# A change to a kernel

A Trainium2 kernel in raw Bass. Each change is traced through the code before it is run; then its result is given, and at the end why.

## The inputs

From the reference program:

~~~python
kernel_name = 'mk_adaln_ffn_d4_seqx_r4_2518c5'
~~~

The reference program's inputs, by name, type and shape:

~~~text
x: float32 [4, 512, 512]
fside_BxSxS_0: float32 [4, 512, 512]
cond_512: float32 [4, 128]
L0_cond_w: float32 [512]
L0_cond_u: float32 [512]
L0_ffn_w1: float32 [2048, 512]
L0_ffn_b1: float32 [2048]
L0_ffn_ln_g: float32 [2048]
L0_ffn_ln_b: float32 [2048]
L0_ffn_w2: float32 [512, 2048]
L0_ffn_b2: float32 [512]
L1_cond_w: float32 [512]
L1_cond_u: float32 [512]
L1_ffn_w_up: float32 [1024, 512]
L1_ffn_w_down: float32 [512, 1024]
L2_cond_w: float32 [512]
L2_cond_u: float32 [512]
L2_ffn_W_gate: float32 [8, 512]
L2_ffn_w_gate_proj: float32 [8, 512, 256]
L2_ffn_w_up_proj: float32 [8, 512, 256]
L2_ffn_w_down_proj: float32 [8, 256, 512]
L3_cond_w: float32 [512]
L3_cond_u: float32 [512]
L3_ffn_SU_ug: float32 [512]
L3_ffn_SU_dp: float32 [2048]
L3_ffn_Wscale_ug: float32 [4096]
L3_ffn_Wscale_dp: float32 [512]
L3_ffn_W_up: float32 [2048, 512]
L3_ffn_W_gate: float32 [2048, 512]
L3_ffn_W_down: float32 [512, 2048]
~~~

## The kernel

This version passes the check below. Parts that the changes do not touch are left out, as marked.

~~~python
from contextlib import ExitStack
import concourse.bass as bass
from concourse import mybir
F32 = mybir.dt.float32
F32R = mybir.dt.float32r
BF16 = mybir.dt.bfloat16
F16 = mybir.dt.float16
U32 = mybir.dt.uint32
ALU = mybir.AluOpType
ACT = mybir.ActivationFunctionType
AXIS = mybir.AxisListType
ds = bass.ds
P = 128
LAYERS = 4
BATCH, TIME, CH = 4, 512, 512
TOK = BATCH * TIME
CT = CH // P
TILES = TOK // P
TPB = TIME // P
UNITS = CT * BATCH
# ... lines 21 to 46 left out
    def at(self, i):
        return self.sem, self.start + (i + 1) * self.step
# ... lines 49 to 51 left out
class Core:
# ... lines 53 to 65 left out
    def queue_event(self, name, slots):
        return [Sem(self.ctx.enter_context(self.nc.semaphore(f"{name}{k}")), 16) for k in range(slots)]
    def dma_event(self, name, slots=2):
# ... lines 69 to 144 left out
class DownTransform:
    def __init__(self, core, scope, src, dst, h, bank, name):
        self.core, self.src, self.dst, self.h, self.bank, self.name = core, src, dst, h, bank, name
# ... lines 148 to 152 left out
    def E(self, name):
        return self.e.setdefault(name, self.core.event(f"{self.name}_{name}"))
# ... lines 155 to 158 left out
    def high(self, eng, i, p):
# ... lines 160 to 163 left out
        eng.activation(self.hi[p][:, :], self.a[p], ACT.Copy).then_inc(*self.E("hi").inc)
# ... lines 165 to 173 left out
    def evacuate(self, eng, i, p):
# ... lines 175 to 177 left out
        eng.activation(self.out[p][:, :], self.bank[:, :], ACT.Copy).then_inc(*self.E("out").inc)
# ... lines 179 to 184 left out
class WholeTransform:
# ... lines 186 to 199 left out
    def evacuate(self, eng, i, p):
# ... lines 201 to 203 left out
        eng.activation(self.out[p][:, :], self.bank[:, :], ACT.Copy).then_inc(*self.out_done.inc)
# ... lines 205 to 212 left out
        self.c, self.parts, self.raw, self.slots = c, parts, raw, len(raw)
# ... lines 214 to 227 left out
class Wkv:
    def __init__(self, core, scope, c, d, out, layer, slots, gate=None, preloads=(), banks=(),
                 first=0, count=UNITS, tiles=None):
        self.preloads, self.layer, self.c, self.banks = preloads, layer, c, banks
        self.core, self.slots, self.gate, self.count = core, slots, gate, count
        of_units = lambda t: t[:, first * TIME:(first + count) * TIME]
        self.d, self.out = {k: of_units(d[k]) for k in ("fside", "ek", "ekv")}, of_units(out)
        of_layer = lambda t: t[:, layer * UNITS + first:layer * UNITS + first + count]
        self.tag = f"wkv{layer}_{first}_"
# ... lines 237 to 245 left out
    def E(self, name):
        return self.e.setdefault(name, self.core.event(self.tag + name))
# ... lines 248 to 411 left out
        eng.activation(r0, fd, ACT.Ln, bias=self.c["tiny"][:, :]).then_inc(*self.E("ln").inc)
    def take_num(self, eng, i, p):
        eng.wait_ge(*self.E("num").at(i))
        eng.activation(self.fn[p][:, :], self.banks[-1][:, :], ACT.Copy).then_inc(*self.E("num_out").inc)
# ... lines 416 to 418 left out
        eng.activation(r0, r0, ACT.Exp, scale=-1.0).then_inc(*self.E("recip").inc)
# ... lines 420 to 433 left out
    def gated(self, eng, i, p):
        fn = self.fn[p][:, :]
        eng.wait_ge(*self.E("ratio").at(i))
        eng.tensor_tensor(fn, self.gate[:, ds(i * TIME, TIME)], fn, ALU.mult).then_inc(*self.E("gated").inc)
    def store(self, eng, i, p):
        eng.wait_ge(*self.E("ratio" if self.gate is None else "gated").at(i))
# ... lines 440 to 445 left out
def front(core, c, d, z_out, down_mid):
# ... lines 447 to 449 left out
    E = lambda n: e.setdefault(n, core.event(f"front_{n}"))
# ... lines 451 to 454 left out
    with ExitStack() as s:
        gate = core.sb(s, "gate", [P, CT * TOK], F32)
        sums_of_wkv = [core.banks(s, f"front_wkv{k}", [P, TIME]) for k in range(2)]
        w = Wkv(core, s, c, d, z_out, 0, SLOTS, gate, banks=sums_of_wkv)
# ... lines 459 to 478 left out
        def _(eng):
# ... lines 480 to 486 left out
            for j in range(UNITS + 4):
                for i in due(j, 0, UNITS):
# ... lines 489 to 493 left out
                for i in due(j, 0, UNITS):
# ... lines 495 to 497 left out
                for i in due(j, 1, UNITS):
                    w.store_ek(eng, i, i % w.slots)
                for i in due(j, 2, UNITS):
                    dt.store(eng, i, i % 2)
                for i in due(j, 4, UNITS):
# ... lines 503 to 506 left out
        def _(eng):
# ... lines 508 to 516 left out
            for j in range(UNITS + 1):
                if j == w1_scale:
                    total(0)
                for i in due(j, 1, UNITS):
                    w.den_on_tensor(eng, i, i % w.slots)
                for i in due(j, 1, UNITS):
                    w.num_on_tensor(eng, i, i % w.slots)
                for i in due(j, 1, UNITS):
# ... lines 525 to 527 left out
        def _(eng):
            def gates(slabs):
                for k in slabs:
                    eng.wait_ge(*x_in.at(k))
                    eng.activation(gate[:, k * TOK:(k + 1) * TOK], c["x"][:, k, :], ACT.Sigmoid).then_inc(*gate_done.inc)
# ... lines 533 to 542 left out
            for j in range(UNITS + 1):
                for i in due(j, 0, UNITS):
# ... lines 545 to 551 left out
                for i in due(j, 1, UNITS):
                    dt.evacuate(eng, i, i % 2)
                for i in due(j, 1, UNITS):
# ... lines 555 to 558 left out
        def _(eng):
# ... lines 560 to 580 left out
            for j in range(UNITS + 2):
# ... lines 582 to 586 left out
                for i in due(j, 0, UNITS):
                    w.cap(eng, i, i % w.slots)
                for i in due(j, 1, UNITS):
                    w.scan_n(eng, i, i % w.slots)
                for i in due(j, 0, UNITS):
# ... lines 592 to 594 left out
                for i in due(j, 0, UNITS):
                    w.scan_d(eng, i, i % w.slots)
                if j == UNITS:
                    add_up(1)
                for i in due(j, 2, UNITS):
# ... lines 600 to 606 left out
    def E(name):
        return e.setdefault(name, core.event(f"l0_{name}"))
# ... lines 609 to 945 left out
def layer1(core, c, d, ratio, wkv_out, down_mid, down_full, load_up):
    nc = core.nc
    e = {}
    def E(name):
        return e.setdefault(name, core.event(f"l1_{name}"))
    OT = FF1 // P
    r_in = core.dma_event("l1_ratio_loaded")
    with ExitStack() as s:
        pair = lambda n, w, dt=F32: core.pair(s, f"l1_{n}_", [P, w], dt)
        col = lambda n: core.pair(s, f"l1_{n}_", [P, 1], F32)
        rt, gate, zh, zl = pair("rt", CH), pair("gate", CH), pair("zh", CH, F32R), pair("zl", CH, F32R)
        z = gate
# ... lines 958 to 1091 left out
        def _(eng):
            def split_z(i, p):
# ... lines 1094 to 1097 left out
                eng.activation(zh[p][:, :], z[p][:, :], ACT.Copy).then_inc(*E("zh").inc)
# ... lines 1099 to 1117 left out
            def split_h(i, p):
# ... lines 1119 to 1123 left out
                eng.activation(hh[p][:, :], sums[p][:, :], ACT.Copy).then_inc(*E("hh").inc)
# ... lines 1125 to 1135 left out
            def gate_row(i, p):
                if i >= 2:
                    eng.wait_ge(*E("zl").at(i - 2))
                eng.activation(t3(gate[p][:, :]), x_tile(i), ACT.Sigmoid).then_inc(*E("gate").inc)
# ... lines 1140 to 1180 left out
        def _(eng):
            def gated(i, p):
# ... lines 1183 to 1185 left out
                eng.wait_ge(*E("gate").at(i))
                eng.tensor_tensor(z[p][:, :], gate[p][:, :], rt[p][:, :], ALU.mult).then_inc(*E("z").inc)
            def sums_and_differences(i, p):
# ... lines 1189 to 1191 left out
                first, second = h[p][:, 0:FF1 // 2], h[p][:, FF1 // 2:]
                eng.tensor_tensor(sums[p][:, 0:FF1 // 2], first, second, ALU.add).then_inc(*E("sum").inc)
                eng.tensor_tensor(sums[p][:, FF1 // 2:], first, second, ALU.subtract).then_inc(*E("difference").inc)
# ... lines 1195 to 1292 left out
class LayerInput:
    def __init__(self, core, scope, c, d, ratio, banks, spare):
        self.core, self.c, self.d, self.ratio = core, c, d, ratio
# ... lines 1296 to 1304 left out
        own = [[core.sb(scope, f"in3_part{k}_{t}", [P, CH], F32)[:, :] for t in range(TPB)] for k in range(2)]
        lent = [[spare[k][:, t * CH:(t + 1) * CH].bitcast(F32) for t in range(TPB)] for k in range(2)]
        self.parts = [own, lent]
        self.diag = [[core.sb(scope, f"in3_diag{k}_{t}", [P, P], F32) for t in range(TPB)] for k in range(2)]
        self.gathered = core.queue_event("in3_gathered", 2 * TPB)
    def E(self, name):
        return self.e.setdefault(name, self.core.event(f"in3_{name}"))
# ... lines 1312 to 1319 left out
    def load_ratio(self, eng, i):
        ratio = self.ratio.rearrange("p (k t) -> p k t", k=CT)
        if i >= 1:
            eng.wait_ge(*self.gathered[(i - 1) % 2 * TPB + TPB - 1].at((i - 1) // 2 * 2 + 1))
        eng.dma_start(self.high(i).bitcast(F32), ratio[:, :, i * TIME:(i + 1) * TIME]).then_inc(*self.ratio_in[i].inc)
    def gather(self, eng, i):
        for t in range(TPB):
            if i >= 2:
                eng.wait_ge(*self.E("cols_of_y").at(CT * (i - 2) + CT - 1))
            for k in range(2):
                at = bass.IndirectOffsetOnAxis(ap=self.c["moe_source"][k][:, i * TPB + t:i * TPB + t + 1], axis=0)
                eng.indirect_dma_start(self.parts[i % 2][k][t], None, self.d["expert_out"], at).then_inc(*self.gathered[i % 2 * TPB + t].inc)
    def diagonals(self, eng, i):
        if i >= 1:
            eng.wait_ge(*self.E("cols_of_y").at(CT * (i - 1) + CT - 1))
        for t in range(TPB):
            for k in range(2):
                weight = self.c["moe_weight"][:, i * TPB + t, k:k + 1]
                last = eng.tensor_scalar(self.diag[k][t][:, :], self.c["ident"][:, :], weight, None, ALU.mult)
        last.then_inc(*self.E("diag").inc)
    def cols_of_y(self, eng, i):
        eng.wait_ge(*self.E("diag").at(i))
        for t in range(TPB):
            eng.wait_ge(*self.gathered[i % 2 * TPB + t].at(i // 2 * 2 + 1))
            for o in range(CT):
# ... lines 1345 to 1347 left out
                if t == TPB - 1:
# ... lines 1349 to 1361 left out
    def gate(self, eng, n):
        eng.wait_ge(*self.E("x").at(n))
        if n >= CT:
            eng.wait_ge(*self.E("z_low").at(n - CT))
        eng.activation(self.g[n % CT][:, :], self.x(n), ACT.Sigmoid).then_inc(*self.E("gate").inc)
    def z_high(self, eng, n):
        eng.wait_ge(*self.E("z").at(n))
        eng.activation(self.high(n // CT)[:, n % CT, :], self.g[n % CT][:, :], ACT.Copy).then_inc(*self.E("z_high").inc)
    def gate_and_round(self, eng, i):
        n = CT * i
        self.gate(eng, n)
        for k in range(CT):
            if k + 1 < CT:
                self.gate(eng, n + k + 1)
            self.z_high(eng, n + k)
    def round_transformed(self, eng, i):
        for j in range(CT):
            eng.wait_ge(*self.E("fwht").at(CT * i + j))
            eng.activation(self.high(i)[:, j, :], self.banks[:, j, :], ACT.Copy).then_inc(*self.E("high").inc)
# ... lines 1381 to 1384 left out
        eng.tensor_tensor(self.x(n), self.x(n), self.banks[:, n % CT, :], ALU.add).then_inc(*self.E("x").inc)
    def z(self, eng, n):
        k, g = n % CT, self.g[n % CT][:, :]
        if n == 0:
            eng.wait_ge(*self.const_in.at(0))
        if k == 0:
            eng.wait_ge(*self.ratio_in[n // CT].at(0))
        eng.wait_ge(*self.E("gate").at(n))
        ratio = self.high(n // CT)[:, k, :].bitcast(F32)
        eng.scalar_tensor_tensor(g, g, self.su[:, k:k + 1], ratio, ALU.mult, ALU.mult).then_inc(*self.E("z").inc)
    def z_low(self, eng, n):
        k, g = n % CT, self.g[n % CT][:, :]
        eng.wait_ge(*self.E("z_high").at(n))
        eng.tensor_tensor(self.low(n // CT)[:, k, :], g, self.high(n // CT)[:, k, :].bitcast(F32), ALU.subtract).then_inc(*self.E("z_low").inc)
    def gated(self, eng, i):
        n = CT * i
        self.residual(eng, n)
        self.residual(eng, n + 1)
        self.z(eng, n)
        self.residual(eng, n + 2)
        self.z(eng, n + 1)
        self.z_low(eng, n)
        self.residual(eng, n + 3)
        self.z(eng, n + 2)
        self.z_low(eng, n + 1)
        self.z(eng, n + 3)
        self.z_low(eng, n + 2)
        self.z_low(eng, n + 3)
    def low_transformed(self, eng, i):
        for j in range(CT):
            eng.wait_ge(*self.E("high").at(CT * i + j))
            eng.tensor_tensor(self.low(i)[:, j, :], self.banks[:, j, :], self.high(i)[:, j, :].bitcast(F32), ALU.subtract).then_inc(*self.E("low").inc)
def experts(core, c, d, ratio, ratio3, up_front, up_in):
    nc = core.nc
# ... lines 1419 to 1430 stand in the diff
    TURNS = -(-NB // TURN)
    chain = Chain(core, "rt_chain", 10)
    links = Chain(core, "rt_links", 1)
    with ExitStack() as s:
        up_back = core.sb(s, "moe_up_back", [P, CT // 2, EXPERTS * WCOL], F32)
        up = [t[:, k, :] for t in (up_front, up_back) for k in range(CT // 2)]
        down_w = core.sb(s, "moe_down", [P, HT * EXPERTS * CH], F32)
        turn = core.sb(s, "rt_turn", [P, CT, P + EXPERTS], F32)
        before = core.sb(s, "rt_before", [P, P], F32)
        index, lane = core.sb(s, "rt_index", [P, EXPERTS], F32), core.sb(s, "rt_lane", [P, 1], F32)
        first_slot = core.sb(s, "rt_first_slot", [P, EXPERTS], F32)
        small = lambda n, k, dt=F32: core.sb(s, f"rt_{n}", [P, TPB, k], dt)
        logit, top_i = small("logit", 8), small("top_i", 8, U32)
        top = core.sb(s, "rt_top", [P, TILES, EXPERTS], F32)
        picked, mask = small("picked", 8), [small(f"mask{p}_", 8) for p in range(2)]
        apart = core.sb(s, "rt_apart", [P, TILES], F32)
        chosen = [core.sb(s, f"rt_chosen{k}", [P, TILES, EXPERTS], F32) for k in range(2)]
        moved = core.sb(s, "rt_moved", [P, TILES, EXPERTS], F32)
        so_far = [core.sb(s, f"rt_so_far{b}", [P, EXPERTS], F32) for b in range(BATCH + 1)]
        weight, source = c["moe_weight"], c["moe_source"]
        slot = [core.sb(s, f"rt_slot{k}", [P, TILES], U32) for k in range(2)]
        shift_of = core.sb(s, "rt_shift_of", [P, EXPERTS], F32)
        there = core.sb(s, "rt_there", [P, TILES], F32)
        count, blocks, ends, passed, skip, pad_f = (core.sb(s, f"rt_{n}", [P, EXPERTS], F32)
                                                    for n in ("count", "blocks", "ends", "passed", "skip", "pad_f"))
        first_pad = core.sb(s, "rt_first_pad", [P, EXPERTS], mybir.dt.int32)
        pair_f, pair_i = core.sb(s, "rt_pair_f", [P, 2], F32), core.sb(s, "rt_pair_i", [P, 2], mybir.dt.int32)
        table = core.sb(s, "rt_table", [1, NB * 2], mybir.dt.int32)
        psum = core.banks(s, "moe_psum", [P, 8 * 512])
        banks = [psum[:, k * 512:(k + 1) * 512] for k in range(8)]
        turned = psum[:, :].rearrange("p (t k n) -> p t k n", t=TPB, k=CT)
        p_rank, p_count = banks[0][:, P + EXPERTS:], banks[2][:, P + EXPERTS:]
        p_zt, p_gu, p_ht, p_eo = banks[0:2], banks[2:4], banks[4:6], banks[6:8]
        with ExitStack() as r:
            zr = [core.sb(r, f"moe_zr{k}", [P, TIME], F32) for k in range(ZRS)]
            g = [core.sb(r, f"moe_g{k}", [P, TIME], F32) for k in range(GATES)]
            zrow = [core.sb(r, f"moe_zrow{k}", [P, CH], F32) for k in range(ROWS)]
            zero = core.sb(r, "moe_zero", [P, CH], F32)
        with ExitStack() as r:
            w = Wkv(core, r, c, d, ratio3, 3, 2, preloads=("recip",))
            zt = [core.sb(r, f"moe_zt{k}", [P, CH], F32) for k in range(ZTS)]
            zc = [core.sb(r, f"moe_zc{k}", [P, CH], F32) for k in range(ZCS)]
            sg = [core.sb(r, f"moe_sg{k}", [P, EXP_H], F32) for k in range(HS)]
            hc = core.pair(r, "moe_hc", [P, EXP_H], F32)
            eo = [core.sb(r, f"moe_eo{k}", [P, CH], F32) for k in range(OUTS)]
        block = s.enter_context(nc.Block())
        x_unit = lambda n: c["x"][:, n % CT, n // CT * TIME:(n // CT + 1) * TIME]
        wide8 = lambda ap: ap.to_broadcast([P, TPB, EXPERTS])
        over_tiles = lambda t, n=TPB: t[:, :].rearrange("p (o e) -> p o e", o=1).to_broadcast([P, n, EXPERTS])
        of_batch = lambda t, b: t[:, b * TPB:(b + 1) * TPB, :]
        def block_of(j, lag, q):
            n = TURN * (j - lag) + q
            return range(n, n + 1) if 0 <= n < NB else ()
        def unit(j, lag, q):
# ... lines 1485 to 1492 stand in the diff
            eng.wait_ge(*E("x_plus_z").at(UNITS - 1))
            eng.wait_ge(*E("rows_of_z").at(UNITS - 1))
        def pad(eng, k):
            row = eng.value_load(first_pad[0:1, k:k + 1], min_val=0, max_val=SPARE_ROWS - P)
            eng.dma_start(d["by_slot"][ds(row, P), :], zero[:, :]).then_inc(*padded[k % 2].inc)
        @block.sync
        def _(eng):
            def load_ratio(n):
                eng.dma_start(zr[n][:, :], ratio[:, ds((n % CT * BATCH + n // CT) * TIME, TIME)]).then_inc(*ratio_in[n].inc)
            def load_up(k):
                eng.dma_start(up[CT // 2 + k], d["moe_up"][:, ds((CT // 2 + k) * EXPERTS * WCOL, EXPERTS * WCOL)]).then_inc(*back_in.inc)
            def load_down(m):
                eng.dma_start(down_w[:, m * DOWN_PIECE:(m + 1) * DOWN_PIECE], d["moe_down"][:, ds(m * DOWN_PIECE, DOWN_PIECE)]).then_inc(*down_in.inc)
            def row_of(j):
                return eng.value_load(table[0:1, 2 * j:2 * j + 1], min_val=0, max_val=SPARE_ROWS)
            def load_block(j):
                row = first_rows[j] if j < 2 else row_of(j)
                if j >= ZTS:
                    eng.wait_ge(*E("cols_of_z").at(j - ZTS))
                eng.dma_start(zt[j % ZTS][:, :], d["by_slot"][ds(row, P), :]).then_inc(*block_in[j % ZTS].inc)
            def store_out(j):
                eng.wait_ge(*E("eo").at(j))
                eng.dma_start(d["expert_out"][ds(j * P, P), :], eo[j % OUTS][:, :]).then_inc(*out_sent[j % OUTS].inc)
            for dst, src in ((turn[:, :, P:], d["router"].rearrange("p (k e) -> p k e", k=CT)), (before[:, :], d["before"]),
                             (index[:, :], d["index"].to_broadcast([P, EXPERTS])), (lane[:, :], d["lane"])):
                eng.dma_start(dst, src).then_inc(*const_in.inc)
            eng.wait_ge(*E("zero").at(0))
            for n in range(UNITS):
                load_ratio(n)
# ... lines 1522 to 1527 stand in the diff
            eng.dma_start(table[0:1, :].rearrange("o (j t) -> o j t", t=2), pair_i[0:NB, :]).then_inc(*table_in.inc)
            for k in range(0, EXPERTS, 2):
                pad(eng, k)
            eng.wait_ge(*table_in.at(0))
            first_rows = [row_of(n) for n in range(2)]
            first_set_over(eng)
            for j in range(TURNS + 2):
                for n in block_of(j, 1, 3):
                    load_block(n)
                for u in unit(j, 1, 0):
                    w.load_ek(eng, u, u % w.slots)
                for u in unit(j, 1, 0):
                    w.load_k(eng, u, u % w.slots)
                for u in unit(j, 1, 1):
                    w.load_ek(eng, u, u % w.slots)
                for n in block_of(j, 1, 4):
                    load_block(n)
                for n in block_of(j, 2, 3):
                    store_out(n)
                for n in block_of(j, 0, 0):
                    load_block(n)
                for u in unit(j, 2, 0):
                    w.store(eng, u, u % w.slots)
                for u in unit(j, 1, 1):
                    w.load_k(eng, u, u % w.slots)
                for n in block_of(j, 0, 1):
                    load_block(n)
                for n in block_of(j, 2, 4):
                    store_out(n)
                for u in unit(j, 2, 1):
                    w.store(eng, u, u % w.slots)
                for n in block_of(j, 0, 2):
                    load_block(n)
                for n in block_of(j, 1, 0):
                    store_out(n)
                for n in block_of(j, 1, 1):
                    store_out(n)
                for n in block_of(j, 1, 2):
                    store_out(n)
            w.stored(eng)
            for p in range(OUTS):
                eng.wait_ge(*out_sent[p].at((NB - 1 - p) // OUTS))
        @block.tensor
        def _(eng):
            def rows_of_z(n):
                b, k = n // CT, n % CT
                if n == 0:
                    eng.wait_ge(*const_in.at(3))
# ... lines 1576 to 1586 stand in the diff
                eng.wait_ge(*E("mask").at(b))
                eng.wait_ge(*E("so_far").at(b))
                if b == BATCH - 1:
                    eng.wait_ge(*E("zrow").at(b * TPB))
                m, ranks = mask[b % 2], p_rank[:, 0:TPB * EXPERTS]
                eng.matmul(ranks, before[:, :], m[:, :, :].rearrange("p t e -> p (t e)"), start=True, stop=False)
                for t in range(TPB - 1):
                    eng.matmul(p_rank[:, (t + 1) * EXPERTS:TPB * EXPERTS].rearrange("p (t e) -> p t e", e=EXPERTS), c["ones"][:, :],
                               m[:, t:t + 1, :].to_broadcast([P, TPB - 1 - t, EXPERTS]), start=False, stop=False)
                eng.matmul(ranks.rearrange("p (t e) -> p t e", e=EXPERTS), c["ones"][:, :],
                           so_far[b][:, :].rearrange("p (o e) -> p o e", o=1).to_broadcast([P, TPB, EXPERTS]),
                           start=False, stop=True).then_inc(*E("rank").inc)
            def counts():
                eng.wait_ge(*E("so_far").at(BATCH))
                eng.wait_ge(*E("zrow").at(TILES - TPB + 1))
                eng.matmul(p_count[:, 0:EXPERTS], c["ones"][:, :], so_far[BATCH][:, :], start=True, stop=True).then_inc(*E("counts").inc)
            def cols_of_z(j):
                eng.wait_ge(*block_in[j % ZTS].at(j // ZTS))
                if j == 0:
                    eng.wait_ge(*E("zrow").at(TILES - 1))
                    eng.wait_ge(*E("counted").at(0))
                elif j >= 2:
                    eng.wait_ge(*E("zc").at(j - 2))
                for k in range(CT):
                    last = eng.transpose(p_zt[j % 2][:, k * P:(k + 1) * P], zt[j % ZTS][:, k * P:(k + 1) * P], c["ident"][:, :])
                last.then_inc(*E("cols_of_z").inc)
            def gate_up(j):
                if j == 0:
                    eng.wait_ge(*up_in.at(UP_AHEAD - 1))
                    eng.wait_ge(*back_in.at(CT // 2 - 1))
                eng.wait_ge(*E("zc").at(j))
                if j >= 2:
                    eng.wait_ge(*E("silu").at(j - 2))
                    eng.wait_ge(*E("h").at(j - 2))
                for k in range(CT):
                    last = eng.matmul(p_gu[j % 2][:, :], zc[j % ZCS][:, k * P:(k + 1) * P], up[k][:, ds(columns[j], WCOL)],
# ... lines 1623 to 1626 left out
            def cols_of_h(j):
# ... lines 1628 to 1630 left out
                for k in range(HT):
                    last = eng.transpose(p_ht[j % 2][:, k * P:(k + 1) * P], sg[j % HS][:, k * P:(k + 1) * P], c["ident"][:, :])
# ... lines 1633 to 1674 left out
                for n in block_of(j, 1, 2):
                    gate_up(n)
                for n in block_of(j, 1, 4):
                    cols_of_z(n)
                for n in block_of(j, 1, 0):
                    down(n)
                for n in block_of(j, 1, 1):
                    cols_of_h(n)
                for n in block_of(j, 1, 3):
                    gate_up(n)
                for n in block_of(j, 1, 2):
                    cols_of_h(n)
                for n in block_of(j, 0, 0):
                    cols_of_z(n)
                for n in block_of(j, 1, 4):
                    gate_up(n)
                for n in block_of(j, 1, 1):
                    down(n)
                for n in block_of(j, 1, 2):
                    down(n)
                for n in block_of(j, 1, 3):
                    cols_of_h(n)
        @block.scalar
        def _(eng):
            def gate(n):
                if n >= GATES:
                    eng.wait_ge(*E("z").at(n - GATES))
                eng.activation(g[n % GATES][:, :], x_unit(n), ACT.Sigmoid).then_inc(*E("gate").inc)
            def weights():
                eng.wait_ge(*E("apart").at(0))
                for k, sign in ((0, 1.0), (1, -1.0)):
                    eng.activation(weight[:, :, k], apart[:, :], ACT.Sigmoid, scale=sign).then_inc(*E("weight").inc)
            def rows(b):
                eng.wait_ge(*E("logit").at(b))
# ... lines 1709 to 1718 stand in the diff
                    eng.wait_ge(*E("gate_up").at(j - ZCS))
                eng.activation(zc[j % ZCS][:, :], p_zt[j % 2][:, :], ACT.Copy).then_inc(*E("zc").inc)
            def silu(j):
                eng.wait_ge(*E("gate_up").at(j))
                if j >= HS:
                    eng.wait_ge(*E("cols_of_h").at(j - HS))
                eng.activation(sg[j % HS][:, :], p_gu[j % 2][:, 0:EXP_H], ACT.Silu).then_inc(*E("silu").inc)
            def take_h(j):
                eng.wait_ge(*E("cols_of_h").at(j))
                if j >= 2:
                    eng.wait_ge(*E("down").at(j - 2))
                eng.activation(hc[j % 2][:, :], p_ht[j % 2][:, 0:EXP_H], ACT.Copy).then_inc(*E("hc").inc)
            def out(j):
                eng.wait_ge(*E("down").at(j))
# ... lines 1733 to 1745 stand in the diff
                pad(eng, k)
            first_set_over(eng)
            eng.preload_act_table_set(EXP_LN_TABLES)
            for j in range(TURNS + 2):
                for u in unit(j, 2, 0):
                    w.take_den(eng, u, u % w.slots)
                for u in unit(j, 2, 0):
                    w.ln(eng, u, u % w.slots)
                for u in unit(j, 2, 0):
                    w.recip_exp(eng, u, u % w.slots)
                for u in unit(j, 2, 1):
                    w.take_den(eng, u, u % w.slots)
                for n in block_of(j, 1, 1):
                    take_z(n)
                for n in block_of(j, 1, 0):
                    silu(n)
                for n in block_of(j, 1, 2):
                    take_z(n)
                for n in block_of(j, 2, 3):
                    out(n)
                for n in block_of(j, 2, 4):
                    take_h(n)
                for u in unit(j, 2, 1):
                    w.ln(eng, u, u % w.slots)
                for n in block_of(j, 1, 0):
                    take_h(n)
                for u in unit(j, 2, 1):
                    w.recip_exp(eng, u, u % w.slots)
                for n in block_of(j, 1, 1):
                    silu(n)
                for n in block_of(j, 1, 3):
                    take_z(n)
                for n in block_of(j, 1, 4):
                    take_z(n)
                for u in unit(j, 1, 0):
                    w.exps(eng, u, u % w.slots)
                for n in block_of(j, 1, 2):
                    silu(n)
                for n in block_of(j, 1, 3):
                    silu(n)
                for n in block_of(j, 2, 4):
                    out(n)
                for n in block_of(j, 1, 1):
                    take_h(n)
                for n in block_of(j, 1, 0):
                    out(n)
                for n in block_of(j, 1, 2):
                    take_h(n)
                for n in block_of(j, 1, 4):
                    silu(n)
                for u in unit(j, 1, 1):
                    w.exps(eng, u, u % w.slots)
                for n in block_of(j, 1, 1):
                    out(n)
                for n in block_of(j, 0, 0):
                    take_z(n)
                for n in block_of(j, 1, 2):
                    out(n)
                for n in block_of(j, 1, 3):
                    take_h(n)
        @block.gpsimd
        def _(eng):
            def scatter(b):
                eng.wait_ge(*E("slots").at(b))
                for i in range(b * TPB, (b + 1) * TPB):
# ... lines 1811 to 1817 stand in the diff
            for j in range(TURNS + 0):
                for u in unit(j, 0, 0):
                    w.products(eng, u, u % w.slots)
                for u in unit(j, 0, 1):
                    w.products(eng, u, u % w.slots)
                for u in unit(j, 0, 0):
                    w.num_u(eng, u, u % w.slots)
                for u in unit(j, 0, 0):
                    w.num_later(eng, u, u % w.slots)
                for u in unit(j, 0, 1):
                    w.num_u(eng, u, u % w.slots)
                for u in unit(j, 0, 1):
                    w.num_later(eng, u, u % w.slots)
        @block.vector
        def _(eng):
            def z(n):
                eng.wait_ge(*ratio_in[n % ZRS].at(n // ZRS))
                eng.wait_ge(*E("gate").at(n))
                eng.tensor_tensor(zr[n][:, :], g[n % GATES][:, :], zr[n][:, :], ALU.mult).then_inc(*E("z").inc)
            def x_plus_z(n):
                eng.wait_ge(*E("z").at(n))
                eng.tensor_tensor(x_unit(n), x_unit(n), zr[n][:, :], ALU.add).then_inc(*E("x_plus_z").inc)
            def logits(b):
                parts = turned[:, :, :, P:P + EXPERTS].rearrange("p t k e -> p t e k")
                eng.wait_ge(*E("rows_of_z").at(CT * b + CT - 1))
                eng.tensor_reduce(logit[:, :, :], parts, AXIS.X, ALU.add).then_inc(*E("logit").inc)
            def route(b):
                link = lambda ins: chain(eng, ins, b)
                eng.wait_ge(*E("logit").at(b))
                for t in range(TPB):
                    link(eng.max(top[:, b * TPB + t, :], logit[:, t, :]))
                for t in range(TPB):
                    link(eng.max_index(top_i[:, t, :], top[:, b * TPB + t, :], logit[:, t, :]))
                for k in range(2):
                    link(eng.tensor_tensor(of_batch(chosen[k], b), over_tiles(index), wide8(top_i[:, :, k:k + 1]), ALU.is_equal))
                m = mask[b % 2]
                eng.tensor_tensor(m[:, :, :], of_batch(chosen[0], b), of_batch(chosen[1], b), ALU.add).then_inc(*E("mask").inc)
                eng.wait_ge(*E("mask").at(b))
                eng.tensor_reduce(picked[:, 0, :], m[:, :, :].rearrange("p t e -> p e t"), AXIS.X, ALU.add).then_inc(*E("of_batch").inc)
                eng.wait_ge(*E("of_batch").at(b))
                eng.tensor_tensor(so_far[b + 1][:, :], so_far[b][:, :], picked[:, 0, :], ALU.add).then_inc(*E("so_far").inc)
            def slots(b):
                link = lambda ins: links(eng, ins, links.n)
                eng.wait_ge(*E("rank").at(b))
                eng.wait_ge(*E("so_far").at(b + 1))
                ranks = p_rank[:, 0:TPB * EXPERTS].rearrange("p (t e) -> p t e", e=EXPERTS)
                for k in range(2):
                    link(eng.tensor_tensor(picked[:, :, :], ranks, of_batch(chosen[k], b), ALU.mult))
                    with nc.allow_low_precision(reason="one whole number and zeros"):
                        total = eng.tensor_reduce(slot[k][:, b * TPB:(b + 1) * TPB], picked[:, :, :], AXIS.X, ALU.add)
                    if k == 0:
                        link(total)
                    else:
                        total.then_inc(*E("slots").inc)
# ... lines 1872 to 1879 left out
                eng.wait_ge(*E("counted").at(0))
                link(eng.tensor_scalar(blocks[:, :], count[:, :], 1.0 / P, 0.49609375, ALU.mult, ALU.add))
                link(eng.tensor_scalar(blocks[:, :], blocks[:, :], ROUND, -ROUND, ALU.add, ALU.add))
                link(eng.tensor_tensor_scan(ends[:, :], c["ones"][:, 0:EXPERTS], blocks[:, :], 0.0, op0=ALU.mult, op1=ALU.add))
                link(eng.tensor_scalar(passed[:, :], ends[:, :], lane[:, :], None, ALU.is_le))
                link(eng.tensor_scalar(skip[:, :], blocks[:, :], -float(P), float(SLOTS_OF_EXPERT), ALU.mult, ALU.add))
                link(eng.tensor_tensor(skip[:, :], skip[:, :], passed[:, :], ALU.mult))
                link(eng.tensor_reduce(pair_f[:, 0:1], skip[:, :], AXIS.X, ALU.add))
                link(eng.tensor_reduce(pair_f[:, 1:2], passed[:, :], AXIS.X, ALU.add))
                link(eng.scalar_tensor_tensor(pair_f[:, 0:1], lane[:, :], float(P), pair_f[:, 0:1], ALU.mult, ALU.add))
                link(eng.tensor_scalar(pair_f[:, 0:1], pair_f[:, 0:1], float(SPARE_ROWS), None, ALU.min))
                link(eng.tensor_scalar(pair_f[:, 1:2], pair_f[:, 1:2], float(EXPERTS - 1), float(WCOL), ALU.min, ALU.mult))
                eng.tensor_copy(pair_i[:, :], pair_f[:, :]).then_inc(*E("table").inc)
            def sources():
                link = lambda ins: links(eng, ins, links.n)
                link(eng.tensor_tensor(shift_of[:, :], ends[:, :], blocks[:, :], ALU.subtract))
                link(eng.scalar_tensor_tensor(shift_of[:, :], shift_of[:, :], float(P), first_slot[:, :], ALU.mult, ALU.subtract))
                for k in range(2):
                    link(eng.tensor_tensor(moved[:, :, :], chosen[k][:, :, :], over_tiles(shift_of, TILES), ALU.mult))
                    link(eng.tensor_reduce(there[:, :], moved[:, :, :], AXIS.X, ALU.add))
                    moved_slot = eng.tensor_tensor(source[k][:, :], there[:, :], slot[k][:, :], ALU.add)
                    if k == 0:
                        link(moved_slot)
                    else:
                        moved_slot.then_inc(*E("sources").inc)
            def hidden(j):
                eng.wait_ge(*E("silu").at(j))
                eng.tensor_tensor(sg[j % HS][:, :], p_gu[j % 2][:, EXP_H:], sg[j % HS][:, :], ALU.mult).then_inc(*E("h").inc)
            eng.memset(zero[:, :], 0.0).then_inc(*E("zero").inc)
            for k in range(CT):
                last = eng.tensor_copy(turn[:, k, 0:P], c["ident"][:, :])
            last.then_inc(*E("turn").inc)
            eng.wait_ge(*const_in.at(3))
            eng.tensor_scalar(so_far[0][:, :], index[:, :], float(SLOTS_OF_EXPERT // P), None, ALU.mult).then_inc(*E("so_far").inc)
# ... lines 1914 to 1940 stand in the diff
                for u in unit(j, 1, 0):
                    w.newton(eng, u, u % w.slots)
                for n in block_of(j, 0, 0):
                    hidden(n)
                for u in unit(j, 1, 0):
                    w.quotient(eng, u, u % w.slots)
                for u in unit(j, 1, 1):
                    w.newton(eng, u, u % w.slots)
                for u in unit(j, 1, 1):
                    w.quotient(eng, u, u % w.slots)
                for u in unit(j, 0, 0):
                    w.scan_alone(eng, u, u % w.slots, "scan_d", False)
                for u in unit(j, 0, 0):
                    w.bound(eng, u, u % w.slots)
                for u in unit(j, 0, 0):
                    w.scan_alone(eng, u, u % w.slots, "scan_n", False)
                for n in block_of(j, 0, 1):
                    hidden(n)
                for u in unit(j, 0, 0):
                    w.scan_alone(eng, u, u % w.slots, "scan_d", True)
                for n in block_of(j, 0, 2):
                    hidden(n)
                for u in unit(j, 0, 0):
                    w.scan_alone(eng, u, u % w.slots, "scan_n", True)
                for u in unit(j, 0, 1):
                    w.bound(eng, u, u % w.slots)
                for u in unit(j, 0, 0):
                    w.both(eng, u, u % w.slots)
                for u in unit(j, 0, 1):
                    w.scan_alone(eng, u, u % w.slots, "scan_d", False)
                for u in unit(j, 0, 0):
                    w.den(eng, u, u % w.slots)
                for n in block_of(j, 0, 3):
                    hidden(n)
# ... lines 1975 to 1986 left out
def gated_ffn(core, c, d, ratio):
    nc = core.nc
    e = {}
    def E(name, step=1):
        return e.setdefault(name, core.event(f"ffn3_{name}", step))
# ... lines 1992 to 1995 left out
    with ExitStack() as s:
# ... lines 1997 to 2013 left out
        def chunk_w(parts, slot, which, k, o):
            at = {"gate": k * CHUNK, "up": GU + k * CHUNK, "down": 2 * GU + k * CH}[which] + o * P
# ... lines 2016 to 2046 left out
        def _(eng):
            def high(i, slot):
# ... lines 2049 to 2054 left out
                elif i == BATCH:
                    eng.wait_ge(*inp.E("cols_of_y").at(UNITS - 1))
                eng.activation(wh[slot // BATCH][:, :], raw[:, :], ACT.Copy).then_inc(*w_hi.inc)
            def silu(i, slot, t):
                eng.wait_ge(*E(f"gate{t}").at(i))
# ... lines 2060 to 2066 left out
            def high_h(i, slot, t):
# ... lines 2068 to 2071 left out
                eng.activation(hh[t][slot % 2][:, :], hf[t][:, :], ACT.Copy).then_inc(*E(f"hh{t}").inc)
# ... lines 2073 to 2123 left out
        def _(eng):
            def product(i, slot, which, t):
                tok = slice(slot % BATCH * TIME, (slot % BATCH + 1) * TIME)
                ps, free, done = (p_g[t], f"silu{t}", f"gate{t}") if which == "gate" else (p_u[t], f"h{t}", f"up{t}")
# ... lines 2128 to 2139 left out
            def gate_up(i, slot):
                for t in range(HT):
                    product(i, slot, "gate", t)
# ... lines 2143 to 2162 left out
            product(0, 0, "gate", 0)
            product(0, 0, "up", 0)
            product(0, 0, "gate", 1)
# ... lines 2166 to 2168 left out
            product(1, 1, "gate", 0)
# ... lines 2170 to 2172 left out
            product(1, 1, "gate", 1)
# ... lines 2174 to 2177 left out
            product(2, 2, "gate", 0)
# ... lines 2179 to 2183 left out
            product(2, 2, "gate", 1)
            product(2, 2, "up", 1)
            for i in range(3, N + 1):
                if i < N:
                    gate_up(i, i % U)
                if i == 3:
                    eng.wait_ge(*inp.E("low").at(UNITS - 1))
# ... lines 2191 to 2256 left out
def build(nc, d, out):
    ctx = ExitStack()
    with ctx:
        core = Core(nc, ctx)
# ... lines 2261 to 2263 left out
        by_slot = nc.dram_tensor("tokens_by_slot", [rows, CH], F32).ap()
        expert_out = nc.dram_tensor("expert_out", [NB * P, CH], F32).ap()
        ek, ekv = (nc.dram_tensor(n, [P, CT * TOK], F32).ap() for n in ("exp_k", "exp_k_times_v"))
        d = dict(d, down3=down_full, out=out, ek=ek, ekv=ekv, by_slot=by_slot, expert_out=expert_out)
# ... lines 2268 to 2313 left out
def kernel(**inputs):
# ... lines 2315 to 2317 left out
    I = {k: np.asarray(v) for k, v in inputs.items()}
# ... lines 2319 to 2322 left out
    def chunked(gate, up):
        parts = [w.reshape(NCHUNK, CT, P, CHUNK).transpose(0, 2, 1, 3).reshape(NCHUNK * P, GU) for w in (gate, up)]
# ... lines 2325 to 2365 left out
~~~

## The check

Each version is built for the chip and then run in the instruction-level simulator with its race detector on. The run must end, and the outputs must be finite and agree with the reference within bounds. A version can fail by a data race, a semaphore race, a deadlock, NaN or inf, wrong values, a read of memory that it has not written, or a refusal by the build. The simulator fills memory that was never written with NaN and refuses most reads of bytes that still belong to an earlier tile. The race detector takes semaphore waits and drains, with what follows from them, as order. Queue order serves between TensorE's matmuls and transposes, except in the row-tile case below; on another engine it does not order a compute instruction's write after an earlier compute instruction's read, whatever the distance. It also counts as data races, when nothing orders them, two engines on one PSUM bank and 32-partition quadrant, reads included; two matmuls from different row tiles of one tiling mode into one bank and quadrant; and two Pool instructions in which different Q7 cores both read or both write the same 16 partitions, the cores being counted from each operand's start partition. A wait on an engine's compute instruction covers its earlier compute instructions. Most reads of SBUF or PSUM bytes last written under another tensor's name are refused, padding included.

## Change 1, to the kernel above

~~~diff
--- before.py
+++ after.py
@@ -1419,12 +1419,12 @@
     e = {}
     def E(name, step=1):
         return e.setdefault(name, core.event(f"moe_{name}", step))
-    ZRS, GATES, ROWS, ZTS, ZCS, HS, OUTS = UNITS, 4, 2 * TPB, 3, 3, 3, 3
+    ZRS, GATES, ROWS, ZTS, ZCS, HS, OUTS = UNITS, 4, 3 * TPB, 3, 3, 3, 3
     const_in = E("constants", 16)
     ratio_in = core.dma_event("moe_ratio_loaded", ZRS)
     down_in, back_in = E("down_loaded", 16), E("up_back_loaded", 16)
     spare_set, table_in, padded = E("spare_rows", 16), E("table_loaded", 16), core.dma_event("moe_padded")
-    scattered = core.queue_event("moe_scattered", ROWS)
+    scattered = core.queue_event("moe_scattered", TPB)
     block_in, out_sent = core.dma_event("moe_block_loaded", ZTS), core.dma_event("moe_out_stored", OUTS)
     DOWN_PIECES, DOWN_PIECE = 4, HT * EXPERTS * CH // 4
     TURN, PER_TURN = 5, 2
@@ -1485,8 +1485,8 @@
             n = PER_TURN * (j - lag) + q
             return range(n, n + 1) if 0 <= n < UNITS else ()
         def first_set_over(eng):
-            for p in range(ROWS):
-                eng.wait_ge(*scattered[p].at(2 * (TILES // ROWS) - 1))
+            for p in range(TPB):
+                eng.wait_ge(*scattered[p].at(2 * BATCH - 1))
             for q in padded:
                 eng.wait_ge(*q.at(EXPERTS // 2 - 1))
             eng.wait_ge(*spare_set.at(0))
@@ -1522,6 +1522,7 @@
             eng.dma_start(d["by_slot"][ds(SPARE_ROWS, P), :], zero[:, :]).then_inc(*spare_set.inc)
             for k in range(CT // 2):
                 load_up(k)
+            eng.wait_ge(*E("slots").at(BATCH - 2))
             for m in range(DOWN_PIECES):
                 load_down(m)
             eng.wait_ge(*E("table").at(0))
@@ -1576,11 +1577,12 @@
                     eng.wait_ge(*E("turn").at(0))
                 eng.wait_ge(*E("z").at(n))
                 if k == 0 and b >= 1:
-                    eng.wait_ge(*E("zrow").at(b * TPB - 1))
                     eng.wait_ge(*E("logit").at(b - 1))
                     if b >= 2:
                         eng.wait_ge(*E("slots").at(b - 2))
                 for t in range(TPB):
+                    if k == 0 and b >= 1:
+                        eng.wait_ge(*E("zrow").at((b - 1) * TPB + t))
                     last = eng.matmul(turned[:, t, k, 0:P + EXPERTS], zr[n][:, t * P:(t + 1) * P], turn[:, k, :], start=True, stop=True)
                 last.then_inc(*E("rows_of_z").inc)
             def rank(b):
@@ -1709,10 +1711,9 @@
                 if b >= 1:
                     eng.wait_ge(*E("slots").at(b - 1))
                 for t in range(TPB):
-                    r = (b * TPB + t) % ROWS
-                    if b >= 2:
-                        eng.wait_ge(*scattered[r].at(2 * (b // 2 - 1) + 1))
-                    eng.activation(zrow[r][:, :].rearrange("p (k n) -> p k n", k=CT), turned[:, t, :, 0:P], ACT.Copy).then_inc(*E("zrow").inc)
+                    if b * TPB >= ROWS:
+                        eng.wait_ge(*scattered[t].at(2 * (b - ROWS // TPB) + 1))
+                    eng.activation(zrow[(b * TPB + t) % ROWS][:, :].rearrange("p (k n) -> p k n", k=CT), turned[:, t, :, 0:P], ACT.Copy).then_inc(*E("zrow").inc)
             def take_z(j):
                 eng.wait_ge(*E("cols_of_z").at(j))
                 if j >= ZCS:
@@ -1733,13 +1734,12 @@
                 if j >= OUTS:
                     eng.wait_ge(*out_sent[j % OUTS].at(j // OUTS - 1))
                 eng.activation(eo[j % OUTS][:, :], p_eo[j % 2][:, :], ACT.Copy).then_inc(*E("eo").inc)
-            for n in range(GATES - 1):
+            for n in range(2 * CT):
                 gate(n)
             for b in range(BATCH):
-                for k in range(CT):
-                    if b * CT + k + GATES - 1 < UNITS:
-                        gate(b * CT + k + GATES - 1)
                 rows(b)
+                for n in range((b + 2) * CT, (b + 3) * CT if b + 2 < BATCH else 0):
+                    gate(n)
             weights()
             eng.wait_ge(*E("pads").at(0))
             for k in range(1, EXPERTS, 2):
@@ -1811,7 +1811,7 @@
                     eng.wait_ge(*E("zrow").at(i))
                     for k in range(2):
                         at = bass.IndirectOffsetOnAxis(ap=slot[k][:, i:i + 1], axis=0)
-                        eng.indirect_dma_start(d["by_slot"], at, zrow[i % ROWS][:, :], None).then_inc(*scattered[i % ROWS].inc)
+                        eng.indirect_dma_start(d["by_slot"], at, zrow[i % ROWS][:, :], None).then_inc(*scattered[i % TPB].inc)
             for b in range(BATCH):
                 scatter(b)
             first_set_over(eng)
@@ -1914,27 +1914,26 @@
             eng.tensor_scalar(first_slot[:, :], index[:, :], float(SLOTS_OF_EXPERT), None, ALU.mult).then_inc(*E("first_slot").inc)
             eng.wait_ge(*E("first_slot").at(0))
             eng.wait_ge(*E("so_far").at(0))
-            for n in range(CT):
+            for n in range(2 * CT):
                 z(n)
-            for b in range(1, BATCH):
-                first = b * CT
-                z(first)
-                logits(b - 1)
-                z(first + 1)
-                route(b - 1)
-                z(first + 2)
-                z(first + 3)
-                slots(b - 1)
-                for n in range(first - CT, first):
-                    x_plus_z(n)
-            logits(BATCH - 1)
-            route(BATCH - 1)
-            for n in range(UNITS - CT, UNITS):
-                x_plus_z(n)
-            slots(BATCH - 1)
+            for b in range(BATCH):
+                logits(b)
+                route(b)
+                if b + 2 < BATCH:
+                    for n in range((b + 2) * CT, (b + 2) * CT + 2):
+                        z(n)
+                else:
+                    for n in range((b - 2) * CT, (b - 2) * CT + CT):
+                        x_plus_z(n)
+                slots(b)
+                if b + 2 < BATCH:
+                    for n in range((b + 2) * CT + 2, (b + 3) * CT):
+                        z(n)
             tables()
             weights_apart()
             sources()
+            for n in range(2 * CT, UNITS):
+                x_plus_z(n)
             first_set_over(eng)
             w.set_ends(eng)
             for j in range(TURNS + 1):
~~~

### Trace

1. Hunks in order.
- H1: `ROWS` goes from 8 to 12, so `zrow` has 12 buffers of [128, 512] fp32. `scattered` shrinks from 8 to `TPB` = 4 semaphores, step 16.
- H2: `first_set_over` waits on `scattered[p].at(2 * BATCH - 1)` for p in 0..3.
- H3: sync waits on `slots.at(2)` before the `load_down` DMAs.
- H4: in `rows_of_z` the wait on `zrow.at(b*TPB-1)` becomes a per-t wait on `zrow.at((b-1)*TPB+t)`, touching PSUM `turned[:, t]`.
- H5: `rows` waits on `scattered[t]` only for `b*TPB >= 12`, and writes `zrow[(4b+t) % 12]`.
- H6: scalar issues gate(0..7) first, then gates of batch b+2 after `rows(b)`, on `g[n % 4]`.
- H7: scatters increment `scattered[i % 4]`.
- H8: vector reorders `z`, `logits`, `route`, `slots`, `x_plus_z`.

2. Space (H1). Four more `zrow` add 4 × 2048 = 8192 bytes per partition in the first inner scope: zr 32 KiB, g 8, zrow 24, zero 2, total 66 KiB against 58. The second scope holds zt, zc, eo (18 KiB), sg, hc and the Wkv buffers. Wkv sizes, `WCOL` and the allocator are left out, so the total cannot be formed.

3. New orders. Scalar: gate0..7, rows0, gate8..11, rows1, gate12..15, rows2, rows3. For b=2 the range is range(16, 0), empty. Vector: z0..7; logits0, route0, z8, z9, slots0, z10, z11; logits1, route1, z12, z13, slots1, z14, z15; logits2, route2, x0..3, slots2; logits3, route3, x4..7, slots3; tables; x8..15. `z`, `gate` and `x_plus_z` stay in ascending order, so each `.at(n)` keeps its meaning. `zr` has 16 buffers, none reused.

4. Deadlock? gate4..7 wait z0..3, which wait gate0..3: met. rows0 waits logit0, which follows z7 and `rows_of_z` 0..3: met. z8 needs gate8, which follows rows0 and waits z4: met. gate10 waits z6, gate12 waits z8. slots0 needs rank0, which needs mask0 and `so_far.at(0)`. The tensor issue loop is left out. `rows_of_z(4)` needs z4, logit0 and zrow0..3, none of which depends on rank0; `rows_of_z(8..11)` needs slots0 and z8..11. If rank(b) precedes batch b+2, as the `slots.at(b-2)` wait required before, there is no cycle. rows1 waits logit1 and slots0; z12 waits gate12, behind rows1: met. rank3 waits zrow12, and rows3 waits logit3, slots2 and scatter0: met. The printed lines show no cycle.

5. `g` reuse. gate(n) waits `z.at(n-4)`, the last reader of that buffer. `x_plus_z(n)` overwrites `x_unit(n)` after `z.at(n)`, which followed `gate.at(n)`. It also waits for z(n)'s write of `zr[n]`. Both close.

6. PSUM per-t wait (H4). `turned` is "p (t k n)" over 4096 columns: 1024 per t, so tile t owns banks 2t and 2t+1. k=0, t writes bank 2t after `zrow.at(4(b-1)+t)`, the scalar read of both banks. By k=1 all four waits have passed. `p_rank` lies in bank 0. rank(b) may run while scalar reads bank 0 in rows(b+1)? rows(b+1) waits `slots.at(b)`, which follows rank(b). Against rows(b) t=0: for b=3 `zrow.at(12)` closes it. For b<3 it depends on rank(b) standing after `rows_of_z(4(b+1))`, whose t=0 wait remains; that loop is left out. slots(b) reading bank 0 against `rows_of_z` of batch b+1: formerly vector ran z(first+3) before slots(b-1), and slots waits rank(b), which by the same order follows those matmuls. Batch b+2 waits `slots.at(b)`. logits(b+1) and slots(b) share one engine and only read.

7. Vector neighbours. route(b) writes `picked[:, 0, :]`, and slots(b) waits `so_far.at(b+1)` before overwriting it. route(b+1) writes `picked` after slots(b)'s reduce read: it waits logit(b+1), issued after slots(b), which covers it. logits(b+1) overwrites `logit`, read by route(b). It waits `rows_of_z.at(4b+7)`; slots(b) between them waited `so_far.at(b+1)`, covering route(b). `mask[b%2]` is rewritten after slots(b-2) waited rank(b-2). `tables` now directly follows slots3, as before. `sources` reads `slot[1]`, written by slots3's last reduce, after `links` waits on later vector instructions, unchanged.

8. `scattered` counts (H2, H5, H7). Each `scattered[t]` gets two DMAs per batch: 32 after b=0, 64, 96, 128. `first_set_over` waits `.at(7)` = 128, the full total, which no partial set meets. The old `.at(3)` = 64 over 8 semaphores gives the same 512.

9. The wait in rows(3): `scattered[t].at(2*(3-3)+1)` = 32. It is meant as "scatter0's two DMAs on tile t have read `zrow[t]`", before `zrow[12 % 12 + t]` is overwritten. Which increments can precede it? scatter(1) for i=4+t waits only `slots.at(1)` and `zrow.at(4+t)`; scatter(2) waits `slots.at(2)` and `zrow.at(8+t)`. Neither rows1 nor rows2 waits on `scattered`, since 4 and 8 are below 12, and gpsimd never waits on it before issuing. So up to six DMAs share `scattered[t]` with nothing ordering their completions, and rows3 starts after slots2, when scatter1 is normally issued. The Trainium skill, "DMA: Bandwidth & Descriptors", states that with DMAs in flight on one semaphore a later one's early engine completions can fill the count before the earlier one has landed, and that sharing a queue does not order completion.

10. Did the old code avoid this? There `scattered[r]` matched `zrow[r]`. rows(2) waited for 32 on it, and scatter(2) on that r needed `zrow.at(i)`, incremented after the wait. Only scatter0's pair could meet it. The new code loses that link: scatter1's and scatter2's increments on `scattered[t]` are unordered with the wait for 32, and scatter1's pair alone could meet it. The consequence is a write to `zrow[t]` not firmly ordered after scatter0's read. The name `queue_event` and the body of `Sem` give no printed guarantee otherwise.

11. H3. `slots.at(2)` needs only ratio and constants, issued earlier on sync. `load_down` is merely delayed, and the later `table` wait follows. `spare_set` and `load_up` stay ahead of it.

12. Weighing. The printed lines show no deadlock and no PSUM conflict, with the tensor loop unseen. The space growth is unresolved and would be met first if it overflowed. The structural fault is step 9: a wait for 32 on a semaphore that six unordered DMAs increment. It is present on every schedule, and the ambiguity arises at the increments or the wait. The forecast is a semaphore race, with a data race on `zrow` second.

Verdict before the run: it fails with a semaphore race (chance of passing: 22 in 100).

### Result

The version failed with a semaphore race.

~~~text
SemaphoreRace: Activation (I-11887) waits for semaphore $171 moe_scattered0 >= 32, which can be met by Pool (I-12587) (incremented it to 16), Pool (I-12590) (incremented it to 32) and also by Pool (I-12645) (incremented it to 80), Pool (I-12648) (incremented it to 96): on hardware the wait may pass after either.
~~~

## Trying a fix

Steps 9 and 10 found this fault: the wait is the one in `rows(3)` at t = 0; 16 and 32 are `scatter(0)`'s pair, 80 and 96 `scatter(2)`'s. Batches 1 and 2 need semaphores apart from batch 0's; batch 3, held by `zrow`, may share.

~~~diff
--- before.py
+++ after.py
@@ -1425,5 +1425,5 @@
     down_in, back_in = E("down_loaded", 16), E("up_back_loaded", 16)
     spare_set, table_in, padded = E("spare_rows", 16), E("table_loaded", 16), core.dma_event("moe_padded")
-    scattered = core.queue_event("moe_scattered", TPB)
+    scattered = core.queue_event("moe_scattered", 2 * TPB)
     block_in, out_sent = core.dma_event("moe_block_loaded", ZTS), core.dma_event("moe_out_stored", OUTS)
     DOWN_PIECES, DOWN_PIECE = 4, HT * EXPERTS * CH // 4
@@ -1486,6 +1486,6 @@
             return range(n, n + 1) if 0 <= n < UNITS else ()
         def first_set_over(eng):
-            for p in range(TPB):
-                eng.wait_ge(*scattered[p].at(2 * BATCH - 1))
+            for p in range(2 * TPB):
+                eng.wait_ge(*scattered[p].at(BATCH - 1))
             for q in padded:
                 eng.wait_ge(*q.at(EXPERTS // 2 - 1))
@@ -1812,5 +1812,5 @@
                     for k in range(2):
                         at = bass.IndirectOffsetOnAxis(ap=slot[k][:, i:i + 1], axis=0)
-                        eng.indirect_dma_start(d["by_slot"], at, zrow[i % ROWS][:, :], None).then_inc(*scattered[i % TPB].inc)
+                        eng.indirect_dma_start(d["by_slot"], at, zrow[i % ROWS][:, :], None).then_inc(*scattered[min(i % ROWS, TPB + i % TPB)].inc)
             for b in range(BATCH):
                 scatter(b)
~~~

Batches 0 and 3 now increment `scattered[t]`, batches 1 and 2 `scattered[TPB + t]`. Before the wait for 32 only batch 0's pair can arrive, because batch 3's scatter waits for `zrow.at(12 + t)`, written after it. Each semaphore ends at 64, the full total that `first_set_over` awaits with `.at(3)`. Eight semaphores match the passing kernel. The remaining risk is a second fault in the reordered routing, whose tensor loop is left out. Chance of passing: 85 in 100.

The patched version passed the check.

The run confirms that the split cures the reported race and that the second fault the forecast feared did not show; the patched version was not run on a chip. The wait in `rows` is unchanged, and the partial count that it awaits now belongs to batch 0 alone; `first_set_over` waits on eight semaphores instead of four. The patch gives up the cut to 4 semaphores, while the 12 `zrow` buffers and the new orders stay. Batches 1 and 2 still share semaphores, but only their full total is awaited, so no other place needs mending.

## Why change 1 failed

A wait below the total is sound when every increment that it does not count is ordered after the wait, or after the increments that it counts. The race message shows the wait for 32 failing that test; the Trainium skill, "DMA: Bandwidth & Descriptors", gives the reason. Before the change `scattered[r]` matched `zrow[r]`, so its next scatter needed a `zrow` increment made after the wait. On a chip the wait could pass early and `zrow[0]` be overwritten while still being scattered (not run).

The trace in hindsight. The forecast was right, and step 9 decided it; step 10 named the lost protection. Step 10 stressed `scatter(1)`, while the message names increments that are by count `scatter(2)`'s, which step 9 also listed; that `scatter(1)`'s pair alone could meet the wait is not confirmed by the message. Steps 2, 4 and 6 rested on left-out lines (Wkv sizes, the allocator, the tensor loop). The patched version keeps 12 `zrow` buffers and the new orders, so the space, deadlock and PSUM doubts are settled for the check. The second-ranked data race on `zrow` is absent there, since its wait can be met by one pair alone.

To carry over. When a change alters the number of buffers or of DMA semaphores, list every DMA that increments a semaphore. For each wait below the total, check that the DMAs it does not count are ordered after that wait, or after the increments it counts. One semaphore per in-flight buffer gives this where the buffer's next DMA is held behind the wait.
